# A change to a kernel

A Trainium2 kernel in raw Bass. Each change is traced through the code before it is run; then its result is given, and at the end why.

## The inputs

From the reference program:

~~~python
kernel_name = 'mk_xattn_ffn_d4_seqx_r8_194e41'
~~~

The reference program's inputs, by name, type and shape:

~~~text
x: float32 [64, 128, 128]
ctx_1024: float32 [64, 120, 128]
fside_BxSxS2_0: float32 [64, 128, 120]
mask_Bx1xSxS2_ik1: int32 [64, 1, 128, 120]
mask_BxSxS2_bk1: bool [64, 128, 120]
L0_xattn_Wq: float32 [128, 128]
L0_xattn_bq: float32 [128]
L0_xattn_Wk: float32 [128, 128]
L0_xattn_bk: float32 [128]
L0_xattn_Wv: float32 [128, 128]
L0_xattn_bv: float32 [128]
L0_xattn_Wo: float32 [128, 128]
L0_xattn_bo: float32 [128]
L0_xattn_distance_scaling: float32 []
L0_ffn_weight: float32 [128, 128]
L1_xattn_W_q: float32 [128, 128]
L1_xattn_b_q: float32 [128]
L1_xattn_W_k: float32 [128, 128]
L1_xattn_b_k: float32 [128]
L1_xattn_W_v: float32 [128, 128]
L1_xattn_b_v: float32 [128]
L1_xattn_W_o: float32 [128, 128]
L1_xattn_b_o: float32 [128]
L1_ffn_w1: float32 [512, 128]
L1_ffn_conv_w: float32 [512, 1, 3]
L1_ffn_conv_b: float32 [512]
L1_ffn_w2: float32 [128, 512]
L2_xattn_Wq: float32 [128, 128]
L2_xattn_Wk: float32 [128, 128]
L2_xattn_Wv: float32 [128, 128]
L2_xattn_Wo: float32 [128, 128]
L2_xattn_bo: float32 [128]
L2_ffn_W1: float32 [8, 128, 512]
L2_ffn_b1: float32 [8, 512]
L2_ffn_W2: float32 [8, 512, 128]
L2_ffn_b2: float32 [8, 128]
L3_xattn_Wq: float32 [128, 128]
L3_xattn_bq: float32 [128]
L3_xattn_Wk: float32 [128, 128]
L3_xattn_bk: float32 [128]
L3_xattn_Wv: float32 [128, 128]
L3_xattn_bv: float32 [128]
L3_ffn_ln1_weight: float32 [128]
L3_ffn_ln1_bias: float32 [128]
L3_ffn_ln2_weight: float32 [128]
L3_ffn_ln2_bias: float32 [128]
L3_ffn_qkv_weight: float32 [256, 128]
L3_ffn_proj_weight: float32 [128, 128]
L3_ffn_router_weight: float32 [128, 8]
L3_ffn_moe_w1: float32 [8, 128, 512]
L3_ffn_moe_w2: float32 [8, 512, 128]
~~~

## The kernel

This version passes the check below. Parts that the changes do not touch are left out, as marked.

~~~python
from contextlib import ExitStack
import numpy as np
import concourse.bass as bass
from concourse import mybir
F32 = mybir.dt.float32
BF16 = mybir.dt.bfloat16
F16 = mybir.dt.float16
I32 = mybir.dt.int32
U8 = mybir.dt.uint8
ALU = mybir.AluOpType
ACT = mybir.ActivationFunctionType
AX = mybir.AxisListType
P = 128
NB = 64
NC = 120
NH = 16
DH = P // NH
HG = 4
NG = NH // HG
NE = 8
# ... lines 21 to 24 left out
QSCALE = [float(1.0 / np.sqrt(np.float32(w))) for w in (DH, DH, DH, P, DH)]
MASKED = -(2.0 ** 100)
ROUND = 1.5 * 2.0 ** 23
# ... lines 28 to 31 left out
def build(nc, d, out):
    with ExitStack() as ctx:
        def sb(name, shape, dt=F32):
            return ctx.enter_context(nc.sbuf_tensor(name, shape, dt))
        x = sb("x", [P, NB, P])
        h_all = sb("h_all", [P, NB, P])
# ... lines 38 to 41 left out
        ident, hada, onesf = cpack[:, 0:P], cpack[:, P:2 * P], cpack[:, 2 * P:3 * P]
        groupmask, inmask = cpack[:, 3 * P:3 * P + NG], cpack[:, 3 * P + NG:3 * P + NG + HG]
        descend = cpack[:, 3 * P + NG + HG:3 * P + NG + HG + NE]
        behind = cpack[:, 3 * P + NG + HG + NE:]
        identb = sb("identb", [P, P], BF16)
# ... lines 47 to 57 stand in the diff
        nmr = sb("nmr", [P, NB])
        t1 = sb("t1", [P, NB])
# ... lines 60 to 66 left out
        biasb = sb("biasb", [P, 2, NC], BF16)
        bias2 = sb("bias2", [P, 2, NC], BF16)
# ... lines 69 to 92 stand in the diff
                                      .rearrange("p (b a n) -> p b a n", b=2, a=4) for k in range(4))
        nrm = ex[:, 0, 0:4 * P].rearrange("p (a n) -> p a n", a=4)
        logs = xT_all[:, :, 0:NC]
        wconv = h_all[:, 0:12, :].rearrange("p a n -> p (a n)").rearrange("p (k n) -> p k n", k=3)
        convb = h_all[0:3, 12:14, :].rearrange("p a n -> p (a n)").bitcast(BF16)
# ... lines 98 to 107 left out
        selbf = workb[:, 0, :]
        ps = ctx.enter_context(nc.psum_tensor("ps", [P, 8, 512], F32))
        a_ps = [ps[:, 0, :], ps[:, 1, :]]
# ... lines 111 to 124 stand in the diff
        ATT = [0, 1, 2, 3, 4]
        USES = {n: ATT for n in names}
        USES.update({n: [0, 1, 2, 3] for n in ("xn_ready", "xbo_ready", "ctx_in0", "ctx_in1")})
# ... lines 128 to 134 stand in the diff
        USES.update({n: [10, 11] for n in ("f_mm", "f_q", "f_qT", "f_qTs", "f_out", "f_nrm", "f_o")})
        USES.update({n: [11] for n in ("f_act", "f_scale")})
        def nth(name, s, i, k=1, n=1):
            return (USES[name].index(s) * NB + i) * n + k
        def nth_dma(name, s, t):
            return 16 * (USES[name].index(s) * (NB // 2) + t + 1)
        def bc(ap, n):
            return ap.unsqueeze(1).to_broadcast([ap.shape[0], n, ap.shape[1]])
        def bl(ap, n):
            return ap.unsqueeze(2).to_broadcast([ap.shape[0], ap.shape[1], n])
        def high(ap):
            return ap.bitcast(BF16).rearrange("p (n two) -> p n two", two=2)[:, :, 1]
        def item(I, k):
            t, j = I
            return t + (j + k) // 2, (j + k) % 2
        def num(I):
            return 2 * I[0] + I[1]
        def at(tensor, i):
            if isinstance(i, int):
                return tensor[:, i, :]
            return tensor[:, bass.ds(i, 1), :].rearrange("p a n -> p (a n)")
# ... lines 156 to 172 left out
        block = ctx.enter_context(nc.Block())
        N_CONSTS, N_WEIGHTS = 6, 9
        @block.sync
# ... lines 176 to 182 stand in the diff
            for c in range(2):
                part = slice(c * NB // 2, (c + 1) * NB // 2)
                sp.dma_start(x[:, part, :], d["x"][part].rearrange("b s n -> s b n")).then_inc(S[f"x_in{c}"], 16)
# ... lines 186 to 191 left out
            sp.dma_start(ex[0:3, 1, 0:FF], d["convb"].to_broadcast([3, FF])).then_inc(S["weights_in"], 16)
            sp.dma_start(b1c[:], d["b1c"]).then_inc(S["weights_in"], 16)
            sp.dma_start(b2c[:], d["b2c"]).then_inc(S["weights_in"], 16)
            for c in range(4):
                part = slice(c * NB // 4, (c + 1) * NB // 4)
# ... lines 197 to 256 left out
            sp.dma_start(rows[:], d["rows"][5].unsqueeze(0).to_broadcast([P, 2, P])).then_inc(S["stage_w_in"], 16)
            for c in range(4):
                sp.wait_ge(S["u_made"], NB // 16 * (c + 1))
                part = slice(c * NB // 4, (c + 1) * NB // 4)
                sp.dma_start(u_dram[part].rearrange("s b n -> b s n"), xT_all[:, part, :]).then_inc(S["u_out"], 16)
# ... lines 262 to 264 left out
            sp.dma_start(rows[:], d["rows"][6].unsqueeze(0).to_broadcast([P, 2, P])).then_inc(S["stage_w_in"], 16)
            for c in range(4):
                part = slice(c * NB // 4, (c + 1) * NB // 4)
                sp.dma_start(xT_all[:, part, :], y_dram[part].rearrange("s b n -> b s n")).then_inc(S[f"y_in{c}"], 16)
# ... lines 269 to 272 left out
        def _(pe):
            pe.wait_ge(S["setup_dve"], 1)
            pe.transpose(ps[:, 0, 0:64].bitcast(BF16), workb[:, 0, 0:P], identb[:]).then_inc(S["setup_pe"], 1)
            pe.matmul(ps[:, 1, 0:P], onesf, work[:, 3, 0:P], start=True, stop=True)
            pe.matmul(ps[:, 2, 0:2], onesf, sm[:, 0:2], start=True, stop=True).then_inc(S["setup_pe"], 1)
# ... lines 278 to 290 stand in the diff
                    else:
                        pe.wait_ge(S[f"u_in{j}"], 2 * nth_dma("u_in0", s, t))
                    mm = pe.transpose(front[:, 0:P], xn[:, j, :], ident)
                    if s < 4:
                        mm = pe.transpose(front[:, P:P + NC], ctx_sb[:, j, :], ident[0:NC, 0:NC])
                    mm.then_inc(S["T_ready"], 1)
                def kv_src(j):
                    return xcT[:, j, 0:P] if s == 4 else xcT[:, j, P:P + NC]
                def project(I):
                    t, j = I
                    pe.wait_ge(S["xcT_ready"], nth("xcT_ready", s, num(I)))
                    pe.matmul(front[:, 0:P], wm[:, 0, :], xcT[:, j, 0:P], start=True, stop=True)
                    pe.matmul(front[:, P:P + nk], wm[:, 1, :], kv_src(j), start=True, stop=True
# ... lines 304 to 428 stand in the diff
            def wait4(name, s, t, j, back_by=0):
                pe.wait_ge(S[name], nth(name, s, 4 * t + j - back_by))
            def hadamard_ffn():
                def four(name, I, k=3):
                    pe.wait_ge(S[name], nth(name, 10, 4 * num(I) + k))
                def turn(I, used):
                    if used:
                        four("f_xT", item(I, -1))
                    for k in range(4):
                        four("f_nrm", I, k)
                        pe.transpose(ps[:, 0, k * P:(k + 1) * P], nrm4[:, I[1], k, :], ident).then_inc(S["f_T"], 1)
# ... lines 440 to 473 left out
                def turn(I, used):
                    for k in range(2):
                        pair("f_xn", I, k)
                        if used and not k:
                            pair("f_xT", item(I, -1))
                        pe.transpose(ps[:, 6, k * P:(k + 1) * P], xn[:, 2 * I[1] + k, :], ident
                                     ).then_inc(S["f_T"], 1)
# ... lines 481 to 521 left out
                def turn(t, bank):
                    for j in range(4):
                        wait4("f_xn", 12, t, j)
                        if bank is None:
                            wait4("f_xT", 12, t, j, 4)
                        elif not j:
                            wait4("f_xT", 12, t, 3, 4)
                        o = ps[:, j, 0:P] if bank is None else ps[:, bank, j * P:(j + 1) * P]
                        pe.transpose(o, xn[:, j, :], ident).then_inc(S["f_T"], 1)
# ... lines 531 to 626 left out
        def _(act):
# ... lines 628 to 630 left out
            def attention(s):
                nk = nkeys(s)
                def copy_turned(I):
                    t, j = I
                    act.wait_ge(S["T_ready"], nth("T_ready", s, num(I)))
                    w = P if s == 4 else P + NC
                    act.copy(xcT[:, j, 0:w], front[:, 0:w]).then_inc(S["xcT_ready"], 1)
# ... lines 638 to 662 stand in the diff
                        return
                    if wait:
                        act.wait_ge(S["T_ready"], nth("T_ready", s, num(I) - 2))
                    act.activation(xn[:, j, :], at(x, num(I)), ACT.Identity, bias=col(nmr, num(I)),
                                   scale=col(rstd, num(I))).then_inc(S["xn_ready"], 1)
# ... lines 668 to 685 stand in the diff
                copy_turned((0, 0))
# ... lines 687 to 693 stand in the diff
                    for j in range(4):
                        act.wait_ge(S["f_T"], nth("f_T", s, 4 * t + j))
                        act.copy(dst(t, j), ps[:, j, 0:P]).then_inc(S["f_xT"], 1)
                return f
            def hadamard_ffn():
                def four(name, I, k=3):
                    act.wait_ge(S[name], nth(name, 10, 4 * num(I) + k))
                def body(I, has):
                    if has(3):
# ... lines 703 to 705 left out
                        for k in range(4):
                            i = 4 * num(new) + k
                            act.activation(nrm4[:, new[1], k, :], at(x, i), ACT.Identity, bias=col(nmr, i),
                                           scale=col(rstd, i)).then_inc(S["f_nrm"], 1)
                    if has(2):
                        far = item(I, 2)
# ... lines 712 to 725 left out
            def conv_ffn():
                def pair(name, I, k=1):
                    act.wait_ge(S[name], nth(name, 11, 2 * num(I) + k))
                def norm(I, used):
                    for k in range(2):
# ... lines 731 to 733 left out
                        act.activation(nrm[:, 2 * I[1] + k, :], at(x, i), ACT.Identity, bias=col(nmr, i),
                                       scale=col(rstd, i)).then_inc(S["f_nrm"], 1)
# ... lines 736 to 844 left out
        def _(dve):
            chain = [0]
            def link(ins):
                chain[0] += 1
                ins.then_inc(S["dve_step"], 1)
                dve.wait_ge(S["dve_step"], chain[0])
            class Loop:
# ... lines 852 to 854 left out
                def turn(self, t):
                    self.t, self.k = t, 0
# ... lines 857 to 864 left out
            def finish_stats(n):
# ... lines 866 to 875 left out
                ins = dve.scalar_tensor_tensor(nmr[:], t2[:], -0.5, rstd[:], ALU.mult, ALU.mult)
                link_go(ins)
            def link_go(ins):
                go[0] += 1
                ins.then_inc(S["stage_go"], 1)
# ... lines 881 to 893 left out
            dve.wait_ge(S["consts_in"], 16 * N_CONSTS)
            link(dve.tensor_copy(identb[:], cpack[:, 0:P]))
# ... lines 896 to 909 stand in the diff
                all_stats(x, c * NB // 2, (c + 1) * NB // 2)
            dve.wait_ge(S["weights_in"], 16 * N_WEIGHTS)
            w0, w1, w2 = work[:, 0, 0:P], work[:, 1, :], work[:, 2, :]
            dve.tensor_reduce(sm[:, 0:1], w1, AX.X, ALU.add, apply_absolute_value=True)
# ... lines 914 to 936 left out
            for r in range(2):
                link(dve.scalar_tensor_tensor(bias_left, convb, behind[0:3, r:r + 1], bias_left, ALU.mult, ALU.add))
                link(dve.tensor_copy(convb, bias_left))
            finish_stats(1)
            def attention(s):
# ... lines 942 to 968 stand in the diff
                    for g in groups:
                        dve.wait_ge(S["a_ready"], nth("a_ready", s, i, g + 1, NG))
                        dve.tensor_reduce(negmax[:, j, HG * g:HG * g + HG],
                                          a_ps[g % 2][:, 0:HG * nk].rearrange("p (a n) -> p a n", a=HG),
                                          AX.X, ALU.max, negate=True).then_inc(S["max_ready"], 1)
                def max_parts(I):
# ... lines 975 to 1021 stand in the diff
                    if s < 4:
# ... lines 1023 to 1053 stand in the diff
                if s < 4:
                    chain[0] += NB
                    dve.wait_ge(S["dve_step"], chain[0])
            def quantise(n, src, k0, hi, tmp, dst, mark, hold, out, dequant=False):
# ... lines 1058 to 1069 left out
                for j in range(n):
                    if dequant:
                        ins = dve.tensor_scalar(dst(j), tmp(j), -ROUND, sc[:, k0 + j, 1:2], ALU.add, ALU.mult)
                    else:
                        ins = dve.tensor_scalar(dst(j), tmp(j), -ROUND, None, ALU.add)
                    ins.then_inc(out, 1)
            def hadamard_ffn():
# ... lines 1077 to 1092 left out
                def add_out(I):
                    four("f_out", I)
                    for k in range(4):
                        dve.scalar_tensor_tensor(scaled4[:, I[1], k, :], ps[:, 4, k * P:(k + 1) * P],
                                                 sc[:, 4 * I[1] + k, 1:2], wscale, ALU.mult, ALU.mult
                                                 ).then_inc(S["scaled"], 1)
                    for k in range(4):
                        i = 4 * num(I) + k
                        dve.wait_ge(S["scaled"], i + 1)
                        dve.tensor_tensor(at(x, i), scaled4[:, I[1], k, :], at(x, i), ALU.add
                                          ).then_inc(S["f_o"], 1)
                    for k in range(4):
                        four("f_o", I, k)
                        bn(4 * num(I) + k).then_inc(S["dve_step"], 1)
# ... lines 1107 to 1145 left out
                def add_out(I):
                    j = 2 * I[1]
                    for k in range(2):
                        i = 2 * num(I) + k
                        pair("f_scale", I, k)
                        pair("f_out", I)
                        dve.scalar_tensor_tensor(at(x, i), ps[:, 5, k * P:(k + 1) * P], sc[:, j + k, 3:4],
                                                 at(x, i), ALU.mult, ALU.add).then_inc(S["f_o"], 1)
                    for k in range(2):
                        pair("f_o", I, k)
                        bn(2 * num(I) + k).then_inc(S["dve_step"], 1)
# ... lines 1157 to 1312 left out
        def _(pool):
            def settled():
                pool.sem_inc(S["pool_step"], 1)
            def attention(s):
                nk = nkeys(s)
                def bias(I, used):
                    t, j = I
                    i = num(I)
# ... lines 1321 to 1327 stand in the diff
                        pool.tensor_tensor(biasf[:, j, :], at(logs, i), dscale[:, 0:1].to_broadcast([P, NC]), ALU.mult
                                           ).then_inc(S["biasf_ready"], 1)
                        pool.wait_ge(S["biasf_ready"], nth("biasf_ready", s, i))
                        settled()
# ... lines 1332 to 1337 left out
                        pool.tensor_copy(bias2[:, j, :], biasf[:, j, :]).then_inc(S["bias2_ready"], 1)
# ... lines 1339 to 1342 left out
                    pool.wait_ge(S[f"bias_in{j}"], nth_dma("bias_in0", s, t))
                    raw = braw[:, j, :].bitcast(I32) if s == 1 else braw_u[:, j, :]
# ... lines 1345 to 1368 stand in the diff
                        pool.wait_ge(S["xn_ready"], nth("xn_ready", s, i))
                        pool.tensor_tensor(at(x, i), at(x, i), rows[:, 1, :], ALU.add).then_inc(S["xbo_ready"], 1)
                    if s == 3:
                        pool.wait_ge(S["xn_ready"], nth("xn_ready", s, i))
                def body(I, has):
# ... lines 1374 to 1380 stand in the diff
                bias((0, 0), False)
                steps(pool, body)
            def expert_back():
                for half in range(2):
                    pool.wait_ge(S["f_acc"], NE * (half + 1))
                    with pool.Fori(half * NB // 8, (half + 1) * NB // 8) as t:
                        for j in range(4):
                            pool.wait_ge(S["f_back"], 4 * t + j + 1)
                            settled()
                            pool.tensor_copy(work[:, j, 0:P], at(h_all, 4 * t + j)).then_inc(S["f_cp"], 1)
            def add_hidden():
                with pool.Fori(0, NB // 4) as t:
                    pool.wait_ge(S["y_added"], t + 1)
                    for j in range(4):
                        i = 4 * t + j
                        pool.tensor_tensor(at(x, i), at(x, i), at(h_all, i), ALU.add).then_inc(S["x_added"], 1)
# ... lines 1397 to 1418 left out
def kernel(**inputs):
# ... lines 1420 to 1429 left out
    groupmask = (p[:, None] // (HG * DH) == np.arange(NG)[None]).astype(f)
    inmask = (p[:, None] // DH % HG == np.arange(HG)[None]).astype(f)
    descend = np.broadcast_to(np.arange(NE, 0, -1, dtype=f), (P, NE))
    behind = -(p[:, None] > np.arange(2)[None]).astype(f)
    cpack = np.concatenate([eye, had, np.ones((P, P), f), groupmask, inmask, descend, behind], axis=1)
    causal2 = np.where(p[None] <= p[:, None], 0.0, MASKED).astype(f)
# ... lines 1436 to 1443 stand in the diff
    qkv = a["L3_ffn_qkv_weight"]
    moe_q, moe_k, moe_v = qkv[r + (h % 2) * DH + e], qkv[r + 2 * DH + e], qkv[r + 3 * DH + e]
    z = np.zeros((P, P), f)
    wm = np.stack([np.stack([w.T for w in ws]) for ws in (
# ... lines 1448 to 1453 left out
    cols = np.stack([a["L0_xattn_bq"], a["L0_xattn_bk"], a["L1_xattn_b_q"], a["L1_xattn_b_k"], zr, zr,
                     a["L3_xattn_bq"], a["L3_xattn_bk"], zr, zr], axis=1)
    rows = np.stack([np.stack(v) for v in (
# ... lines 1457 to 1479 left out
~~~

## The check

Each version is built for the chip and then run in the instruction-level simulator with its race detector on. The run must end, and the outputs must be finite and agree with the reference within bounds. A version can fail by a data race, a semaphore race, a deadlock, NaN or inf, wrong values, a read of memory that it has not written, or a refusal by the build. The simulator fills memory that was never written with NaN and refuses most reads of bytes that still belong to an earlier tile.

## Change 1, to the kernel above

~~~diff
--- before.py
+++ after.py
@@ -47,11 +47,11 @@
         causalb = sb("causalb", [P, 2, P], BF16)
         trib = sb("trib", [P, P], BF16)
         onesb = sb("onesb", [P, P], BF16)
-        selb = sb("selb", [P, NH, P], BF16)
+        selb = sb("selb", [P, HG, P], BF16)
+        onesp = sb("onesp", [P, HG, HG * DH])
         wm = sb("wm", [P, 4, P])
         cols = sb("cols", [P, 10])
-        qscale = sb("qscale", [P, 5, NG])
-        qbias = sb("qbias", [P, 5, NG])
+        qbias = sb("qbias", [P, 5])
         rows = sb("rows", [P, 2, P])
         stats = sb("stats", [P, NB, 6])
         rstd = sb("rstd", [P, NB])
@@ -69,24 +69,20 @@
         bias3 = sb("bias3", [P, 2, NC], BF16)
         xcT = sb("xcT", [P, 2, 2 * P])
         qk = sb("qk", [P, 4, FF])
-        qgrp = qk[:, 0:2, :].rearrange("p a (g n) -> p a g n", g=NG)
+        qs = qk[:, 0:2, 0:P]
         kblk = qk[:, 2:4, :]
-        vf = sb("vf", [P, 2, P])
-        vparts = sb("vparts", [P, 2, NH, 3, DH + 1], BF16)
-        vleft = sb("vleft", [P, P])
-        osum = sb("osum", [P, 2, NH, DH + 1])
+        vpad = sb("vpad", [P, 2, HG, P])
         negmax = sb("negmax", [P, 2, NH])
         mparts = sb("mparts", [P, 2, P], BF16)
         mT = sb("mT", [P, 2, P], BF16)
         ex = sb("ex", [P, 2, NH * P])
-        exl = sb("exl", [P, 2, NH * P], F16)
-        rec = sb("rec", [P, 2, NH])
-        o_sb = sb("o_sb", [P, 2, P])
+        ffb = sb("ffb", [P, 2, NH * P], BF16)
+        rec = sb("rec", [P, 2, P])
         oT = sb("oT", [P, 2, P])
         y_sb = sb("y_sb", [P, 2, P])
         work = qk[:, :, :]
-        workb = exl[:, 0, :].bitcast(BF16).rearrange("p (a n) -> p a n", a=4)
-        qT = exl[:, 1, :].bitcast(BF16).rearrange("p (a n) -> p a n", a=4)
+        workb = ffb[:, 0, :].rearrange("p (a n) -> p a n", a=4)
+        qT = ffb[:, 1, :].rearrange("p (a n) -> p a n", a=4)
         xqT = sb("xqT", [P, 4, P + 2])
         sc = sb("sc", [P, 8, 4])
         nrm4, nT4, round4, scaled4 = (ex[:, k // 2, (k % 2) * 1024:(k % 2 + 1) * 1024]
@@ -111,14 +107,14 @@
         b_ps = [ps[:, 2:4, :].rearrange("p a n -> p (a n)"), ps[:, 4:6, :].rearrange("p a n -> p (a n)")]
         front, back = ps[:, 6, :], ps[:, 7, :]
         mT_ps = ps[:, 0, 0:64].bitcast(BF16)
-        oT_ps = ps[:, 1, 0:P]
+        num_ps, den_ps, v_ps, o_ps = (back[:, k * P:(k + 1) * P] for k in range(4))
         u_dram = nc.dram_tensor("u_dram", [NB, P, P], F32, kind="Internal").ap()
         y_dram = nc.dram_tensor("y_dram", [NB, P, P], F32, kind="Internal").ap()
         names = """consts_in weights_in stage_w_in u_out ctx_in0 ctx_in1 bias_in0 bias_in1 u_in0 u_in1
             y_out0 y_out1 y_in0 y_in1 y_in2 y_in3 moe_w_in out_done stage_go sq_in sq_out dve_step setup_dve setup_pe
-            xn_ready T_ready xcT_ready proj_ready vproj_ready vf_ready v1_ready vleft_ready v2_ready vparts_ready osum_ready el_ready q_ready k_ready bln_ready
+            xn_ready T_ready xcT_ready proj_ready vproj_ready vpad_ready q_ready k_ready bln_ready
             biasf_ready bias_ready bleft_ready bias2_ready bias3_ready a_ready max_ready mparts_ready mT_out mT_ready b_ready e_ready pv_ready rec_ready eps_ready
-            o_ready oT_out oT_ready wo_ready xbo_ready x_done
+            o_ready wo_ready xbo_ready x_done
             f_nrm f_o f_scale q0_step scaled qx_step qh_step f_xn f_T f_xT f_mm f_q f_qT f_qTs f_out f_act f_up f_gelu f_down f_acc f_cp f_back f_backT
             f_lg f_copied h_ready un_ready hn_ready hn_scaled u_made y_added x_added x_in0 x_in1 dist_in0 dist_in1 dist_in2 dist_in3 tiny_ready pool_step route_dve route_pe route_act ffn2_done sp_step""".split()
         S = {n: ctx.enter_context(nc.semaphore(n)) for n in names}
@@ -128,7 +124,7 @@
         USES.update({n: [0, 1, 3] for n in ("bias_ready",)})
         USES.update({n: [1, 3] for n in ("bias_in0", "bias_in1")})
         USES.update({n: [0] for n in ("bln_ready", "biasf_ready", "bleft_ready", "bias2_ready", "bias3_ready")})
-        USES.update({n: [0, 1, 2, 4] for n in ("oT_out", "oT_ready", "wo_ready", "rec_ready")})
+        USES.update({n: [3] for n in ("eps_ready",)})
         USES.update({n: [4] for n in ("u_in0", "u_in1", "y_out0", "y_out1")})
         USES.update({n: [10, 11, 12, 13] for n in ("f_T", "f_xT")})
         USES.update({n: [11, 12, 13] for n in ("f_xn",)})
@@ -176,7 +172,7 @@
         def _(sp):
             sp.dma_start(cpack[:], d["cpack"]).then_inc(S["consts_in"], 16)
             sp.dma_start(h_all[:, 32:36, :], d["bpack"]).then_inc(S["consts_in"], 16)
-            sp.dma_start(h_all[:, 36:36 + NH, :], d["selpack"]).then_inc(S["consts_in"], 16)
+            sp.dma_start(h_all[:, 36:36 + HG, :], d["selpack"]).then_inc(S["consts_in"], 16)
             sp.dma_start(cols[:], d["cols"]).then_inc(S["consts_in"], 16)
             sp.dma_start(dscale[:], d["dscale"].to_broadcast([P, 1])).then_inc(S["consts_in"], 16)
             sp.dma_start(router[:], d["router"]).then_inc(S["consts_in"], 16)
@@ -278,13 +274,12 @@
             def attention(s):
                 nk = nkeys(s)
                 bias = {0: biasb, 1: biasb, 3: biasb}.get(s)
-                def turn(I, first=False, out_read=False):
+                def turn(I, first=False):
                     t, j = I
                     i = num(I)
-                    if out_read and s != 3:
-                        pe.wait_ge(S["x_done"], nth("x_done", s, i - 4))
                     if not first:
-                        pe.wait_ge(S["vf_ready"], nth("vf_ready", s, i - 1))
+                        pe.wait_ge(S["q_ready"], nth("q_ready", s, i - 1))
+                        pe.wait_ge(S["k_ready"], nth("k_ready", s, i - 1))
                     if s < 4:
                         pe.wait_ge(S["xn_ready"], nth("xn_ready", s, i))
                         pe.wait_ge(S[f"ctx_in{j}"], nth_dma("ctx_in0", s, t))
@@ -304,125 +299,115 @@
                               ).then_inc(S["proj_ready"], 1)
                 def project_v(I):
                     t, j = I
-                    pe.wait_ge(S["q_ready"], nth("q_ready", s, num(I)))
-                    pe.wait_ge(S["k_ready"], nth("k_ready", s, num(I)))
-                    pe.matmul(front[0:nk, 2 * P:3 * P], kv_src(j), wm[:, 2, :], start=True, stop=True
+                    pe.matmul(v_ps[0:nk, :], kv_src(j), wm[:, 2, :], start=True, stop=True
                               ).then_inc(S["vproj_ready"], 1)
-                def scores_by_query(I, first, groups):
+                def scores_by_query(I, first, half):
                     t, j = I
                     i = num(I)
-                    if 0 in groups:
+                    if half == 0:
                         pe.wait_ge(S["q_ready"], nth("q_ready", s, i))
                         pe.wait_ge(S["k_ready"], nth("k_ready", s, i))
                         if bias is not None:
                             pe.wait_ge(S["bias_ready"], nth("bias_ready", s, i))
                     b = biasb[:, j, 0:nk] if bias is not None else causalb[:, (0 if s == 2 else 1), 0:nk]
-                    for g in groups:
-                        if not (first and g < 2):
-                            pe.wait_ge(S["max_ready"], nth("max_ready", s, i, g - 1, NG))
-                        pe.matmul(a_ps[g % 2][:, 0:HG * nk], identb[:], bc(b, HG), start=True, stop=False)
-                        pe.matmul(a_ps[g % 2][:, 0:HG * nk], high(qgrp[:, j, g, :]),
-                                  high(kblk[:, j, 0:HG * nk]), start=False, stop=True
-                                  ).then_inc(S["a_ready"], 1)
+                    for c in range(2):
+                        if half or not first:
+                            pe.wait_ge(S["max_ready"], nth("max_ready", s, i, 2 * half + c - 1, NG))
+                        pe.matmul(a_ps[c][:, 0:HG * nk], identb[:], bc(b, HG), start=True, stop=False)
+                    for c in range(2):
+                        g = 2 * half + c
+                        of = slice(g * 32, g * 32 + 32)
+                        pe.matmul(a_ps[c][:, 0:HG * nk], high(qs[of, j, :]), high(kblk[of, j, 0:HG * nk]),
+                                  start=False, stop=True).then_inc(S["a_ready"], 1)
                 def turn_max(I):
                     t, j = I
                     pe.wait_ge(S["mparts_ready"], nth("mparts_ready", s, num(I), 2, 2))
                     pe.transpose(mT_ps, mparts[:, j, :], identb[:]).then_inc(S["mT_out"], 1)
-                def scores_by_key(I, first, k):
+                def bank(g):
+                    return b_ps[g // 2][0:nk, (g % 2) * 512:(g % 2) * 512 + 512]
+                def scores_by_key(I, first):
                     t, j = I
                     i = num(I)
-                    if s == 0 and k == 0:
+                    if s == 0:
                         pe.wait_ge(S["bias3_ready"], nth("bias3_ready", s, i))
-                    if k % 2 == 0 and not first:
-                        pe.wait_ge(S["e_ready"], nth("e_ready", s, i - 1, k // 2 + 1, 2))
-                    o = b_ps[k // 2][0:nk, (k % 2) * 512:(k % 2) * 512 + 512]
                     b = biasb[:, j, 0:nk] if bias is not None else causalb[:, (0 if s == 2 else 1), 0:nk]
-                    pe.matmul(o, b, bc(identb[:], NG), start=True, stop=False, skip_group_check=True)
-                    if s == 0:
-                        for part in (bias2, bias3):
-                            pe.matmul(o, part[:, j, :], bc(identb[:], NG), start=False, stop=False,
-                                      skip_group_check=True)
-                    pe.matmul(o, kblk[:, j, k * nk:(k + 1) * nk], qgrp[:, j, :, :], start=False, stop=False,
-                              skip_group_check=True)
-                def less_max(I, k):
-                    t, j = I
-                    if k == 0:
-                        pe.wait_ge(S["mT_ready"], nth("mT_ready", s, num(I)))
-                    o = b_ps[k // 2][0:nk, (k % 2) * 512:(k % 2) * 512 + 512]
+                    parts = [b, bias2[:, j, :], bias3[:, j, :]] if s == 0 else [b]
                     for g in range(NG):
-                        mm = pe.matmul(o[:, g * P:(g + 1) * P], selb[:, HG * g + k, 0:nk], mT[:, j, :],
-                                       start=False, stop=True, skip_group_check=True)
-                    if k % 2:
-                        mm.then_inc(S["b_ready"], 1)
-                def values(I, first, half):
+                        if g % 2 == 0 and not first:
+                            pe.wait_ge(S["e_ready"], nth("e_ready", s, i - 1, g // 2 + 1, 2))
+                        for n, part in enumerate(parts):
+                            pe.matmul(bank(g), part, bc(identb[:], HG), start=n == 0, stop=False, skip_group_check=True)
+                    for k in range(HG):
+                        for g in range(NG):
+                            of = slice(g * 32, g * 32 + 32)
+                            pe.matmul(bank(g)[:, k * P:(k + 1) * P], kblk[of, j, k * nk:(k + 1) * nk], qs[of, j, :],
+                                      start=False, stop=False, skip_group_check=True)
+                def less_max(I):
+                    t, j = I
+                    pe.wait_ge(S["mT_ready"], nth("mT_ready", s, num(I)))
+                    for k in range(HG):
+                        for g in range(NG):
+                            of = slice(g * 32, g * 32 + 32)
+                            mm = pe.matmul(bank(g)[:, k * P:(k + 1) * P], selb[of, k, 0:nk], mT[of, j, :],
+                                           start=False, stop=True, skip_group_check=True)
+                    mm.then_inc(S["b_ready"], 1)
+                def values(I, first):
                     t, j = I
                     i = num(I)
-                    if half == 0:
-                        pe.wait_ge(S["vparts_ready"], nth("vparts_ready", s, i))
-                        if not first:
-                            pe.wait_ge(S["osum_ready"], nth("osum_ready", s, i - 1))
-                    pe.wait_ge(S["el_ready"], nth("el_ready", s, i, half + 1, 2))
-                    for block in range(8 * half, 8 * half + 8):
-                        h = block % NG * HG + block // NG
-                        o, q = back[:, h * 27:h * 27 + 27], slice(block * P, (block + 1) * P)
-                        v = vparts[0:nk, j, h, :, :].rearrange("p a e -> p (a e)")
-                        pe.matmul(o, high(ex[0:nk, j, q]), v, start=True, stop=False)
-                        mm = pe.matmul(o, exl[0:nk, j, q], v, start=False, stop=True)
-                    if half:
-                        mm.then_inc(S["pv_ready"], 1)
-                def turn_out(I):
+                    pe.wait_ge(S["vpad_ready"], nth("vpad_ready", s, i))
+                    if not first:
+                        pe.wait_ge(S["o_ready"], nth("o_ready", s, i - 1))
+                    pe.wait_ge(S["e_ready"], nth("e_ready", s, i, 2, 2))
+                    for part in range(2):
+                        for k in range(HG):
+                            for g in range(NG):
+                                of = slice(g * 32, g * 32 + 32)
+                                h = g * HG + k
+                                v = vpad[0:nk, j, k, of] if part == 0 else onesp[0:nk, k, :]
+                                mm = pe.matmul((num_ps, den_ps)[part][of, :], v, ex[0:nk, j, h * P:(h + 1) * P],
+                                               start=part == 0 and k == 0, stop=k == HG - 1, skip_group_check=True)
+                    mm.then_inc(S["pv_ready"], 1)
+                def project_out(I, v_read):
+                    t, j = I
+                    if v_read:
+                        pe.wait_ge(S["vpad_ready"], nth("vpad_ready", s, num(I) + 2))
+                    pe.wait_ge(S["o_ready"], nth("o_ready", s, num(I)))
                     if s == 3:
-                        return
-                    t, j = I
-                    pe.wait_ge(S["o_ready"], nth("o_ready", s, num(I)))
-                    pe.transpose(oT_ps, o_sb[:, j, :], ident).then_inc(S["oT_out"], 1)
-                def project_out(I):
-                    if s == 3:
-                        return
-                    t, j = I
-                    pe.wait_ge(S["oT_ready"], nth("oT_ready", s, num(I)))
-                    pe.matmul(front[:, 3 * P:4 * P], oT[:, j, :], wm[:, 3, :], start=True, stop=True
-                              ).then_inc(S["wo_ready"], 1)
+                        mm = pe.transpose(o_ps, oT[:, j, :], ident)
+                    else:
+                        mm = pe.matmul(o_ps, oT[:, j, :], wm[:, 3, :], start=True, stop=True)
+                    mm.then_inc(S["wo_ready"], 1)
                 def body(I, has):
                     now, done, last, nxt, far = I, item(I, -2), item(I, -1), item(I, 1), item(I, 2)
-                    first = not has(-1)
                     if has(0):
-                        scores_by_key(now, first, 0)
                         turn_max(now)
-                        scores_by_key(now, first, 1)
+                        scores_by_key(now, not has(-1))
+                        less_max(now)
+                    if has(1):
+                        scores_by_query(nxt, False, 0)
                     if has(-2):
-                        turn_out(done)
-                    if has(0):
-                        less_max(now, 0)
-                        less_max(now, 1)
-                        scores_by_key(now, first, 2)
+                        project_out(done, has(0))
+                    if has(2):
+                        turn(far)
+                    if has(1):
+                        scores_by_query(nxt, False, 1)
+                    if has(-2):
+                        pe.wait_ge(S["x_done"], nth("x_done", s, num(done)))
+                    elif has(0):
+                        pe.wait_ge(S["vpad_ready"], nth("vpad_ready", s, num(now)))
                     if has(1):
                         project_v(nxt)
-                    if has(-2):
-                        project_out(done)
-                    if has(1):
-                        scores_by_query(nxt, False, (0, 1))
-                    if has(0):
-                        less_max(now, 2)
                     if has(-1):
-                        values(last, not has(-2), 0)
-                    if has(2):
-                        turn(far, False, has(-2))
-                    if has(0):
-                        scores_by_key(now, first, 3)
-                        less_max(now, 3)
-                    if has(1):
-                        scores_by_query(nxt, False, (2, 3))
+                        values(last, not has(-2))
                     if has(2):
                         project(far)
-                    if has(-1):
-                        values(last, not has(-2), 1)
                 pe.wait_ge(S["stage_go"], GO[s])
                 pe.wait_ge(S["stage_w_in"], W_IN[s])
                 turn((0, 0), True)
                 project((0, 0))
                 project_v((0, 0))
-                scores_by_query((0, 0), True, range(NG))
+                scores_by_query((0, 0), True, 0)
+                scores_by_query((0, 0), True, 1)
                 turn((0, 1))
                 project((0, 1))
                 steps(pe, body)
@@ -638,25 +623,17 @@
                 def scale_q(I):
                     t, j = I
                     act.wait_ge(S["proj_ready"], nth("proj_ready", s, num(I)))
-                    for g in range(NG):
-                        ins = act.activation(qgrp[:, j, g, :], front[:, 0:P], ACT.Identity,
-                                             bias=qbias[:, s, g:g + 1], scale=qscale[:, s, g:g + 1])
-                    ins.then_inc(S["q_ready"], 1)
+                    act.activation(qs[:, j, :], front[:, 0:P], ACT.Identity, bias=qbias[:, s:s + 1],
+                                   scale=QSCALE[s]).then_inc(S["q_ready"], 1)
                 def copy_max(I):
                     t, j = I
                     act.wait_ge(S["mT_out"], nth("mT_out", s, num(I)))
                     act.copy(mT[:, j, :], mT_ps).then_inc(S["mT_ready"], 1)
                 def exps(I, c):
                     t, j = I
-                    act.wait_ge(S["b_ready"], nth("b_ready", s, num(I), c + 1, 2))
+                    act.wait_ge(S["b_ready"], nth("b_ready", s, num(I)))
                     act.activation(ex[0:nk, j, c * 1024:(c + 1) * 1024], b_ps[c][0:nk, :], ACT.Exp
                                    ).then_inc(S["e_ready"], 1)
-                def copy_out(I):
-                    t, j = I
-                    if s == 3:
-                        return
-                    act.wait_ge(S["oT_out"], nth("oT_out", s, num(I)))
-                    act.copy(oT[:, j, :], oT_ps).then_inc(S["oT_ready"], 1)
                 def norm_in(I, wait=True):
                     t, j = I
                     if s == 4:
@@ -668,18 +645,15 @@
                 def body(I, has):
                     if has(0):
                         copy_max(I)
-                    if has(-2):
-                        copy_out(item(I, -2))
+                    if has(1):
+                        scale_q(item(I, 1))
                     if has(0):
                         exps(I, 0)
+                        exps(I, 1)
                     if has(3):
                         norm_in(item(I, 3))
                     if has(2):
                         copy_turned(item(I, 2))
-                    if has(0):
-                        exps(I, 1)
-                    if has(2):
-                        scale_q(item(I, 2))
                 act.wait_ge(S["stage_go"], GO[s])
                 norm_in((0, 0), False)
                 norm_in((0, 1), False)
@@ -687,7 +661,6 @@
                 norm_in((1, 0))
                 scale_q((0, 0))
                 copy_turned((0, 1))
-                scale_q((0, 1))
                 steps(act, body)
             def turned(s, dst):
                 def f(t):
@@ -896,14 +869,15 @@
             dve.tensor_copy(causalb[:], h_all[:, 32:34, :])
             dve.tensor_copy(trib[:], h_all[:, 34, :])
             dve.tensor_copy(onesb[:], h_all[:, 35, :])
-            dve.tensor_copy(selb[:], h_all[:, 36:36 + NH, :])
+            dve.tensor_copy(selb[:], h_all[:, 36:36 + HG, :])
             dve.memset(mparts[:], 0.0)
-            link(dve.memset(vparts[:], 0.0))
-            dve.memset(vparts[:, :, :, 0, DH:DH + 1], 1.0)
+            link(dve.memset(onesp[:], 0.0))
+            for k in range(HG):
+                dve.memset(onesp[:, k, k * DH:(k + 1) * DH], 1.0)
+            dve.memset(vpad[:], 0.0)
             dve.memset(xqT[:], 0.0)
             for s in range(5):
-                dve.tensor_scalar(qscale[:, s, :], groupmask, QSCALE[s], None, ALU.mult)
-                dve.tensor_scalar(qbias[:, s, :], groupmask, cols[:, 2 * s:2 * s + 1], QSCALE[s], ALU.mult, ALU.mult)
+                dve.tensor_scalar(qbias[:, s:s + 1], cols[:, 2 * s:2 * s + 1], QSCALE[s], None, ALU.mult)
             link(dve.scalar_tensor_tensor(dscale[:], dscale[:], -1.0, dscale[:], ALU.mult, ALU.min))
             for c in range(2):
                 dve.wait_ge(S[f"x_in{c}"], 16)
@@ -942,27 +916,22 @@
                 nk = nkeys(s)
                 def keys(I):
                     t, j = I
+                    dve.wait_ge(S["proj_ready"], nth("proj_ready", s, num(I)))
                     dve.wait_ge(S["q_ready"], nth("q_ready", s, num(I)))
-                    dve.wait_ge(S["proj_ready"], nth("proj_ready", s, num(I)))
                     dve.scalar_tensor_tensor(
                         kblk[:, j, 0:HG * nk].rearrange("p (a n) -> p a n", a=HG), bc(front[:, P:P + nk], HG),
                         cols[:, 2 * s + 1:2 * s + 2], bl(inmask, nk), ALU.add, ALU.mult
                     ).then_inc(S["k_ready"], 1)
-                def values_in(I, used, out=False):
-                    t, j = I
-                    if used:
-                        dve.wait_ge(S["vparts_ready"], nth("vparts_ready", s, num(I) - 2))
-                    if out:
-                        dve.wait_ge(S["wo_ready"], nth("wo_ready", s, num(I) - 3))
+                def values_in(I):
+                    t, j = I
                     dve.wait_ge(S["vproj_ready"], nth("vproj_ready", s, num(I)))
-                    dve.tensor_tensor(vf[0:nk, j, :], front[0:nk, 2 * P:3 * P], rows[0:nk, 0, :], ALU.add
-                                      ).then_inc(S["vf_ready"], 1)
-                def low_parts(I, c):
-                    t, j = I
-                    dve.wait_ge(S["e_ready"], nth("e_ready", s, num(I), c + 1, 2))
-                    e = ex[0:nk, j, c * 1024:(c + 1) * 1024]
-                    dve.tensor_tensor(exl[0:nk, j, c * 1024:(c + 1) * 1024], e, high(e), ALU.subtract
-                                      ).then_inc(S["el_ready"], 1)
+                    by_head = "p (c k e) -> p c k e", {"c": NG, "k": HG}
+                    for k in range(HG):
+                        ins = dve.tensor_tensor(
+                            vpad[0:nk, j, k, :].rearrange(by_head[0], **by_head[1])[:, :, k, :],
+                            v_ps[0:nk, :].rearrange(by_head[0], **by_head[1])[:, :, k, :],
+                            rows[0:nk, 0, :].rearrange(by_head[0], **by_head[1])[:, :, k, :], ALU.add)
+                    ins.then_inc(S["vpad_ready"], 1)
                 def maxima(I, groups):
                     t, j = I
                     i = num(I)
@@ -975,47 +944,41 @@
                     t, j = I
                     i = num(I)
                     dve.wait_ge(S["max_ready"], nth("max_ready", s, i, NG, NG))
-                    hi, low, whole = mparts[:, j, 0:NH], mparts[:, j, NH:2 * NH], negmax[:, j, :]
-                    dve.tensor_copy(hi, whole).then_inc(S["mparts_ready"], 1)
-                    dve.wait_ge(S["mparts_ready"], nth("mparts_ready", s, i, 1, 2))
-                    dve.tensor_tensor(low, whole, hi, ALU.subtract
-                                      ).then_inc(S["mparts_ready"], 1)
+                    by_group = mparts[:, j, :].rearrange("p (g r) -> p g r", g=NG)
+                    hi, low = by_group[:, :, 0:HG], by_group[:, :, HG:2 * HG]
+                    whole = negmax[:, j, :].rearrange("p (g k) -> p g k", g=NG)
+                    if s == 3:
+                        dve.tensor_scalar(hi, whole, -MASKED / 2, None, ALU.min).then_inc(S["mparts_ready"], 1)
+                        dve.wait_ge(S["mparts_ready"], nth("mparts_ready", s, i, 1, 2))
+                        dve.scalar_tensor_tensor(low, whole, -MASKED / 2, hi, ALU.min, ALU.subtract
+                                                 ).then_inc(S["mparts_ready"], 1)
+                    else:
+                        dve.tensor_copy(hi, whole).then_inc(S["mparts_ready"], 1)
+                        dve.wait_ge(S["mparts_ready"], nth("mparts_ready", s, i, 1, 2))
+                        dve.tensor_tensor(low, whole, hi, ALU.subtract).then_inc(S["mparts_ready"], 1)
                 def divide(I):
                     t, j = I
                     i = num(I)
                     dve.wait_ge(S["pv_ready"], nth("pv_ready", s, i))
-                    pv = osum[:, j, :, :]
-                    dve.tensor_reduce(pv, back[:, 0:NH * 27].rearrange("p (h a e) -> p h e a", h=NH, a=3),
-                                      AX.X, ALU.add).then_inc(S["osum_ready"], 1)
-                    dve.wait_ge(S["osum_ready"], nth("osum_ready", s, i))
+                    den = den_ps
                     if s == 3:
-                        dve.tensor_scalar(rec[:, j, :], pv[:, :, 8], 1e-6, None, ALU.add).then_inc(S["eps_ready"], 1)
-                        dve.wait_ge(S["eps_ready"], nth_o(i, 1))
-                        dve.reciprocal(rec[:, j, :], rec[:, j, :]).then_inc(S["eps_ready"], 1)
-                        dve.wait_ge(S["eps_ready"], nth_o(i, 2))
-                        dve.scalar_tensor_tensor(rec[:, j, :], negmax[:, j, :], -MASKED / 2, rec[:, j, :],
-                                                 ALU.is_lt, ALU.mult).then_inc(S["eps_ready"], 1)
-                        dve.wait_ge(S["eps_ready"], nth_o(i, 3))
-                    else:
-                        dve.reciprocal(rec[:, j, :], pv[:, :, 8]).then_inc(S["rec_ready"], 1)
-                        dve.wait_ge(S["rec_ready"], nth("rec_ready", s, i))
-                    dve.tensor_tensor(o_sb[:, j, :].rearrange("p (h e) -> p h e", e=DH), pv[:, :, 0:DH],
-                                      bl(rec[:, j, :], DH), ALU.mult).then_inc(S["o_ready"], 1)
-                def nth_o(i, k):
-                    return i * 3 + k
+                        dve.tensor_scalar(rec[:, j, :], den_ps, 1e-6, None, ALU.add).then_inc(S["eps_ready"], 1)
+                        dve.wait_ge(S["eps_ready"], nth("eps_ready", s, i))
+                        den = rec[:, j, :]
+                    dve.reciprocal(rec[:, j, :], den).then_inc(S["rec_ready"], 1)
+                    dve.wait_ge(S["rec_ready"], nth("rec_ready", s, i))
+                    dve.tensor_tensor(oT[:, j, :], num_ps, rec[:, j, :], ALU.mult).then_inc(S["o_ready"], 1)
                 def add_out(I):
                     t, j = I
                     i = num(I)
-                    if s == 3:
-                        dve.wait_ge(S["o_ready"], nth("o_ready", s, i))
-                        ins = dve.tensor_tensor(at(x, i), o_sb[:, j, :], at(x, i), ALU.add)
-                    elif s < 3:
+                    if s < 4:
                         dve.wait_ge(S["wo_ready"], nth("wo_ready", s, i))
-                        dve.wait_ge(S["xbo_ready"], nth("xbo_ready", s, i))
-                        ins = dve.tensor_tensor(at(x, i), front[:, 3 * P:4 * P], at(x, i), ALU.add)
+                        if s < 3:
+                            dve.wait_ge(S["xbo_ready"], nth("xbo_ready", s, i))
+                        ins = dve.tensor_tensor(at(x, i), o_ps, at(x, i), ALU.add)
                     else:
                         dve.wait_ge(S["wo_ready"], nth("wo_ready", s, i))
-                        ins = dve.tensor_copy(y_sb[:, j, :], front[:, 3 * P:4 * P])
+                        ins = dve.tensor_copy(y_sb[:, j, :], o_ps)
                     ins.then_inc(S["x_done"], 1)
                 def new_stats(I):
                     i = num(I)
@@ -1023,31 +986,26 @@
                         dve.wait_ge(S["x_done"], nth("x_done", s, i))
                         bn(i).then_inc(S["dve_step"], 1)
                 def body(I, has):
-                    done, last, nxt = item(I, -2), item(I, -1), item(I, 1)
+                    done, nxt = item(I, -2), item(I, 1)
                     if has(-2):
                         divide(done)
+                    if has(0):
+                        values_in(I)
                     if has(1):
                         keys(nxt)
-                    if has(-1):
-                        low_parts(last, 0)
                     if has(1):
-                        values_in(nxt, has(-1), has(-2) and s != 3)
+                        maxima(nxt, (0, 1))
                     if has(-2):
                         if s == 4 and has(-4):
                             dve.wait_ge(S[f"y_out{done[1]}"], 2 * nth_dma("y_out0", 4, done[0] - 1))
                         add_out(done)
-                    if has(-1):
-                        low_parts(last, 1)
-                    if has(1):
-                        maxima(nxt, (0, 1))
-                    if has(-2):
-                        new_stats(done)
                     if has(1):
                         maxima(nxt, (2, 3))
                         max_parts(nxt)
+                    if has(-2):
+                        new_stats(done)
                 dve.wait_ge(S["stage_w_in"], W_IN[s])
                 keys((0, 0))
-                values_in((0, 0), False)
                 maxima((0, 0), range(NG))
                 max_parts((0, 0))
                 steps(dve, body)
@@ -1321,7 +1279,7 @@
                     if s not in (0, 1, 3):
                         return
                     if used:
-                        pool.wait_ge(S["b_ready"], nth("b_ready", s, i - 2, 2, 2))
+                        pool.wait_ge(S["b_ready"], nth("b_ready", s, i - 2))
                     if s == 0:
                         pool.wait_ge(S["bln_ready"], nth("bln_ready", s, i))
                         settled()
@@ -1345,24 +1303,6 @@
                     settled()
                     pool.tensor_scalar(biasb[:, j, :], raw, 0.0, MASKED, ALU.is_equal, ALU.mult
                                        ).then_inc(S["bias_ready"], 1)
-                def split_v(I, used):
-                    t, j = I
-                    i = num(I)
-                    v = vf[0:nk, j, :].rearrange("p (h e) -> p h e", e=DH)
-                    left = vleft[0:nk, :].rearrange("p (h e) -> p h e", e=DH)
-                    v1, v2, v3 = (vparts[0:nk, j, :, k, 0:DH] for k in range(3))
-                    pool.wait_ge(S["vf_ready"], nth("vf_ready", s, i))
-                    if used:
-                        pool.wait_ge(S["pv_ready"], nth("pv_ready", s, i - 2))
-                    settled()
-                    pool.tensor_copy(v1, v).then_inc(S["v1_ready"], 1)
-                    pool.wait_ge(S["v1_ready"], nth("v1_ready", s, i))
-                    pool.tensor_tensor(left, v, v1, ALU.subtract).then_inc(S["vleft_ready"], 1)
-                    pool.wait_ge(S["vleft_ready"], nth("vleft_ready", s, i))
-                    settled()
-                    pool.tensor_copy(v2, left).then_inc(S["v2_ready"], 1)
-                    pool.wait_ge(S["v2_ready"], nth("v2_ready", s, i))
-                    pool.tensor_tensor(v3, left, v2, ALU.subtract).then_inc(S["vparts_ready"], 1)
                 def add_bo(I):
                     i = num(I)
                     if s < 3:
@@ -1374,7 +1314,6 @@
                     if has(1):
                         bias(item(I, 1), has(-1))
                     if has(0):
-                        split_v(I, has(-2))
                         add_bo(I)
                 pool.wait_ge(S["stage_go"], GO[s])
                 pool.wait_ge(S["stage_w_in"], W_IN[s])
@@ -1436,8 +1375,8 @@
     causal4 = np.where((p[None] // NB == p[:, None] // NB) & (p[None] <= p[:, None]), 0.0, MASKED).astype(f)
     tri = (p[:, None] < p[None]).astype(f)
     bpack = np.stack([causal2, causal4, tri, np.ones((P, P), f)], axis=1)
-    sel = ((p[:, None] < 2 * NH) & (p[:, None] % NH == np.arange(NH)[None])).astype(f)
-    selpack = np.ascontiguousarray(np.broadcast_to(sel[:, :, None], (P, NH, P)))
+    sel = ((p[:, None] % 32 < 2 * HG) & (p[:, None] % HG == np.arange(HG)[None])).astype(f)
+    selpack = np.ascontiguousarray(np.broadcast_to(sel[:, :, None], (P, HG, P)))
     h = np.arange(P) // DH
     r = (h // 2) * 4 * DH
     e = np.arange(P) % DH
~~~

### Trace

1. The hunks in order:
   - SBUF names: `selb` shrinks to HG, `onesp` is new, `qs` replaces `qgrp`, `vpad` replaces `vf`/`vparts`, `ffb` replaces `exl`, `rec` becomes [P,2,P].
   - PSUM: bank 7 is split into `num_ps, den_ps, v_ps, o_ps`.
   - Semaphores: `vpad_ready` is new, several names go, `eps_ready` is used in stage 3 only, and `rec_ready`/`wo_ready` in all five.
   - `selpack` becomes 4 planes at `h_all[:, 36:40]`.
   - PE: row-tiled scores and max subtraction, column-tiled values, new body order.
   - ACT: one `scale_q`, moved to i+1; `copy_out` removed.
   - DVE: setup memsets, `values_in`, `max_parts`, `divide`, `add_out`, body order.
   - Pool: `b_ready` count, `split_v` removed. Host: `sel`.

2. Space. Per partition, `vpad` adds 4096 bytes, `rec` 896 and `onesp` 512. `selb` gives back 3072, `vparts` 1728, `osum` 1152, `vf` 1024, `o_sb` 1024 and `vleft` 512. The total falls. `ffb` has the bytes of the old `exl`, so the `workb` and `qT` views keep their shapes.

3. First writes. `onesp` is memset, linked, then given ones in columns 8k..8k+7. `vpad` is memset before the later `link(... dscale ...)`. `qbias` is written from `cols`, and `mparts` keeps its memset. The linked instructions and the stage start follow these writes, and PE opens with `stage_go`.

4. Do the row tiles collide in PSUM? The Trainium skill's PSUM page says that different row tiles must not write one bank × quadrant together. In `scores_by_query`, g=0 writes bank 0 and g=1 bank 1; g=2 and g=3 come after new full-row bias matmuls and `max_ready` waits. In `scores_by_key` and `less_max`, g=0..3 write banks 2, 3, 4, 5, one row tile each. In `values` all matmuls start at row 0 and differ in column tile, which may share a bank. Closed.

5. Accumulate bits. A bias matmul with start covers each score bank; the rest add. In `values`, start is set at part 0, k=0 for each g, clearing bank 7 in quadrant g. The denominator's k=0 matmul then finds clear bits and overwrites; k=1..3 add. `v_ps` from `project_v(i+1)` was written just before in the same bank. Its bits are cleared, but the data stays readable.

6. Bank 7 between PE and DVE, middle trip i. PE runs `project_out(i-2)`, the `x_done(i-2)` wait, `project_v(i+1)`, then `values(i-1)`. DVE in body i+1 runs `divide(i-1)`, whose `pv_ready(i-1)` comes after both PE writes, and only then `values_in(i+1)`. PE's next write there is `project_out(i-1)`, behind `vpad_ready` for i+1 and `o_ready(i-1)`. DVE `add_out` then reads `o_ps`, and PE waits for `x_done` before `project_v`.

7. First trips of bank 7. The prologue writes `v_ps` for 0. Body 0 waits `vpad_ready(0)` before `project_v(1)`. Body 1 waits `vpad_ready(1)`, then runs `project_v(2)` and `values(0)`. DVE body 2 starts with `divide(0)`. Body 2 on PE waits for `vpad_ready` 3. Tail body 64 has no v wait, but `o_ready(62)` follows `values_in(63)` on DVE. Body 65 waits for `o_ready(63)`. No overlap.

8. Bank 6. `project(i+2)` writes q and k; ACT `scale_q` reads first, and `keys` waits for `q_ready`, so ACT and DVE do not read together. `turn(i+2)` waits for q and k of i+1 before writing. `project(i+2)` waits for `xcT_ready`. Nothing else remains in `front`.

9. Bank 0. `mT_ps` is written after `mparts_ready`, hence after every maximum of i. `scores_by_query(i+1)` follows `less_max(i)`, which waits for `mT_ready(i)`, so the ACT read is over.

10. SBUF slots.
    - `scale_q(i+1)` overwrites the q of i-1: `proj_ready(i+1)` is posted in body i-1 after `scores_by_key(i-1)`.
    - `ex` slot i was read by `values(i-2)` in body i-1; `b_ready(i)` comes later, and the TensorE page states that matmuls complete in order.
    - `vpad` slot i is written after `divide(i-2)`, hence after `pv_ready(i-2)`.
    - `xcT` is rewritten after `T_ready(i+2)` in body i, past `project_v(i)` in body i-1.
    - `oT` for i-2 was last read by `project_out(i-4)`, before `wo_ready(i-4)`, which DVE has already waited for.
    - Bias slot: Pool waits for `b_ready(i-2)`, now one per item.

11. Deadlock, body 2. DVE: `divide(0)` has `pv_ready` from PE body 1; `values_in(2)` has its projection from body 1; `keys(3)` needs `scale_q(3)`, which ACT issues after `copy_max(2)`. PE posts scores g=0,1, then `project_out(0)`. DVE does `maxima(3,(0,1))`, then `add_out(0)`. PE `turn(4)` and half 1 need only max 0,1; then PE waits for `x_done(0)`, which DVE gives before `maxima(2,3)`. No cycle. ACT body 0 can run `scale_q(1)` because `project(1)` is in the PE prologue.

12. Counts. `max_ready` for half 0 asks 4i+c-1, for half 1 4i+1+c, matching the bank's last reader; the first item skips half 0 only. `eps_ready` gives one per item, target i+1. `wo_ready` is posted in stage 3 too, by the transpose.

13. Values. Head 4g+k lies in partitions 32g+8k onward; `inmask` keeps those 8 rows of `kblk`, so K=32 suffices. Score bank g, column k·128 goes to `ex` column h·128. `mparts` puts high parts at 32g+k and low at 32g+4+k; `sel` picks `p % 32 < 8` and `p % 4 == k`. `vpad` and `onesp` leave head k's own rows, and the sum over k fills 32 channels. `oT` is then channel by query, right as stationary for `wm[:, 3]`.

14. Do fully masked rows of stage 3 give a wrong number? negmax near 2^100 is capped to 2^99; the masked score becomes -2^99, exp gives 0, and the quotient is 0/1e-6 = 0, matching the removed mask. No NaN. An ordinary row is below the cap.

15. Legality. Row and column tiles start at 0/32/64/96. Each DVE instruction has at most one PSUM tensor input (`v_ps` with `rows`, `num_ps` with `rec`, `o_ps` with x), and Pool touches none. The `wm` DMA is in left-out lines, so nothing is claimed from it.

16. The riskiest access is the shared bank 7, where `project_out` could meet the `v_ps` read. The `vpad_ready` wait at `num(I) + 2` and the `x_done` wait close it. The printed lines show no fault, so a pass is forecast.

Verdict before the run: it passes the check (chance of passing: 80 in 100).

### Result

The version passed the check. It also gave the right result on a Trainium2 chip.

## Why change 1 passed

A near version failed with a data race:

~~~text
PsumBankConflict: PSUM bank conflict (core 0): Activation READ(ps) and the earlier PE WRITE(ps) both use PSUM bank 6, partitions 0-31, and nothing orders them: the earlier instruction is PE instruction #6 and engine Activation is only synchronized with PE instructions through #5.
Prior Instruction I-814 :  PE Matmult out=[dt.float32@ps_set+3328:[[4096, 120], [1, 128]]] in=[dt.float32@wm_set+256:[[512, 128], [1, 128]], dt.float32@xcT_set+128:[[512, 128], [1, 120]]] start_tensor_calc=True stop_tensor_calc=True tile_size=(128, 128) tile_position=(0, 0)  update:S[vproj_ready]++1
[cut]
~~~

From that version to this one (the hunks that bear on the fault; 8 others are left out):

~~~diff
--- before.py
+++ after.py
@@ -108,5 +108,5 @@
         front, back = ps[:, 6, :], ps[:, 7, :]
         mT_ps = ps[:, 0, 0:64].bitcast(BF16)
-        num_ps, den_ps = back[:, 0:P], back[:, P:2 * P]
+        num_ps, den_ps, v_ps, o_ps = (back[:, k * P:(k + 1) * P] for k in range(4))
         u_dram = nc.dram_tensor("u_dram", [NB, P, P], F32, kind="Internal").ap()
         y_dram = nc.dram_tensor("y_dram", [NB, P, P], F32, kind="Internal").ap()
@@ -300,11 +298,7 @@
                     pe.matmul(front[:, P:P + nk], wm[:, 1, :], kv_src(j), start=True, stop=True
                               ).then_inc(S["proj_ready"], 1)
-                def project_v(I, out_read, turned):
-                    t, j = I
-                    if out_read:
-                        pe.wait_ge(S["x_done"], nth("x_done", s, num(I) - 3))
-                    if turned:
-                        pe.wait_ge(S["xcT_ready"], nth("xcT_ready", s, num(I) + 1))
-                    pe.matmul(front[0:nk, 2 * P:3 * P], kv_src(j), wm[:, 2, :], start=True, stop=True
+                def project_v(I):
+                    t, j = I
+                    pe.matmul(v_ps[0:nk, :], kv_src(j), wm[:, 2, :], start=True, stop=True
                               ).then_inc(S["vproj_ready"], 1)
                 def scores_by_query(I, first, half):
@@ -409,6 +405,6 @@
                 pe.wait_ge(S["stage_w_in"], W_IN[s])
                 turn((0, 0), True)
-                project_v((0, 0), False, False)
                 project((0, 0))
+                project_v((0, 0))
                 scores_by_query((0, 0), True, 0)
                 scores_by_query((0, 0), True, 1)
@@ -933,5 +930,5 @@
                         ins = dve.tensor_tensor(
                             vpad[0:nk, j, k, :].rearrange(by_head[0], **by_head[1])[:, :, k, :],
-                            front[0:nk, 2 * P:3 * P].rearrange(by_head[0], **by_head[1])[:, :, k, :],
+                            v_ps[0:nk, :].rearrange(by_head[0], **by_head[1])[:, :, k, :],
                             rows[0:nk, 0, :].rearrange(by_head[0], **by_head[1])[:, :, k, :], ALU.add)
                     ins.then_inc(S["vpad_ready"], 1)
~~~

The v projection was the easiest place to break. `project_v` carries no wait: it reads `xcT` and relies on `project`, issued earlier on PE, whose `pe.wait_ge(S["xcT_ready"], ...)` comes first. The order `project((0, 0))` then `project_v((0, 0))` keeps this, and `v_ps` now lies in bank 7, away from `front`.

The near version issued `project_v((0, 0), False, False)` before `project((0, 0))`, with its result in `front[0:nk, 2 * P:3 * P]`. The message's offset fits: 3328 = 6·512 + 256, updating `vproj_ready`. Three setup instructions and two transposes in `turn` make five PE instructions, so #6 is that matmul. ACT is synchronised through #5, the one that posts `T_ready`. The reader is therefore likely `copy_turned((0, 0))`, whose source is `front[:, 0:w]`; the message does not name it. The missing wait would also let the matmul read `xcT` early.

The PSUM page decides the case: two engines may not use one bank × quadrant at once, even at disjoint columns. The message agrees. In the steady state of bank 7, `vpad_ready` at `num(I) + 2`, `o_ready` and `x_done` on PE, and `pv_ready` at the head of `divide` and `wo_ready` in `add_out` on DVE, alternate PE and DVE.

The trace in hindsight. The steps that decided it are 6 and 7 for bank 7 and 8 for bank 6. Step 11 is false where it says "PE `turn(4)` and half 1 need only max 0,1": that holds for half 1, but `turn` also waits for `q_ready` and `k_ready` of item 3, `xn_ready` of item 4 and `ctx_in{j}` in stages below 4. The engine waits close: `keys(3)` precedes the maxima on DVE, and `norm_in` for item 4 is in ACT body 1. The DMA behind `ctx_in{j}` is on left-out lines. Step 7 runs the first trips but never says that `project_v((0, 0))` borrows its `xcT_ready` wait from `project`, the point where the near version broke. Step 15 leaves the `wm` DMA, on left-out lines, open; the pass supports it for the simulated run.

To carry over. When a PSUM result moves or a matmul is reordered in a prologue, check which earlier instruction's wait covers its operand, and whether another engine may still be reading the same bank at other columns.
